# A change to a kernel

A Trainium2 kernel in Tile for eight cores. Each change is traced through the code before it is run; then its result is given, and at the end why.

## The inputs

From the reference program:

~~~python
kernel_name = 'mk_decoder_postln_d1_seqx_r4_56c701'
~~~

The reference program's inputs, by name, type and shape, before any split over the cores:

~~~text
x: bfloat16 [1, 2048, 256]
ctx_1024: bfloat16 [1, 1601, 256]
L0_attn_Wq: bfloat16 [64, 256]
L0_attn_Wk: bfloat16 [64, 256]
L0_attn_Wv: bfloat16 [64, 256]
L0_attn_Wo: bfloat16 [256, 64]
L0_xattn_Wq: bfloat16 [256, 1024]
L0_xattn_Wkv: bfloat16 [256, 2048]
L0_xattn_Wout: bfloat16 [1024, 256]
L0_xattn_bout: bfloat16 [256]
L0_ffn_w1_w: bfloat16 [1024, 256]
L0_ffn_w1_s: bfloat16 [1024]
L0_ffn_w2_w: bfloat16 [1024, 256]
L0_ffn_w2_s: bfloat16 [1024]
L0_ffn_h1_w: bfloat16 [1024, 1024]
L0_ffn_h1_s: bfloat16 [1024]
L0_ffn_h2_w: bfloat16 [1024, 1024]
L0_ffn_h2_s: bfloat16 [1024]
L0_ffn_w3_w: bfloat16 [256, 1024]
L0_ffn_w3_s: bfloat16 [256]
~~~

## The kernel

This version passes the check below.

~~~python
import numpy as np
import concourse.bass as bass
import concourse.tile as tile
from concourse import mybir
from concourse.expressions import smin
from concourse.libnrt import ArmIdentity, get_dma_mask_from_physical
BF = mybir.dt.bfloat16
F32 = mybir.dt.float32
AF = mybir.ActivationFunctionType
OP = mybir.AluOpType
ET = mybir.EngineType
AX = ("core_a", "core_b", "hbm")
NCTX = 1601
D = 256
H = 1024
ROWS = 256
CORES = 128
def _bf16(v):
    b = (int(np.float32(v).view(np.uint32)) + 0x8000) & 0xFFFF0000
    return float(np.uint32(b).view(np.float32))
EDEN = (_bf16(1e-6), _bf16(1e-6 - _bf16(1e-6)))
def input_shard_spec():
    return {"x": (None, AX, None), "L0_xattn_Wkv": (AX, None)}
def _table():
    t = np.zeros((8, 16), np.float32)
    for r in range(8):
        t[r, 0:8] = np.arange(8) < r
        t[r, 8] = -float(256 * r - min(256 * r, NCTX - 256))
        t[r, 9] = float(NCTX - 256 * r)
    return t
def kernel(tc, ins, outs):
    nc = tc.nc
    out = outs[0]
    x, ctx = ins["x"], ins["ctx_1024"]
    wq, wk, wv, wo = (ins["L0_attn_W" + c] for c in "qkvo")
    xwkv, xwout, xbout = ins["L0_xattn_Wkv"], ins["L0_xattn_Wout"], ins["L0_xattn_bout"]
    w1, w2, h1, h2, w3 = (ins["L0_ffn_%s_w" % n] for n in ("w1", "w2", "h1", "h2", "w3"))
    s1, s2, sh1, sh2, s3 = (ins["L0_ffn_%s_s" % n] for n in ("w1", "w2", "h1", "h2", "w3"))
    dep_sync = mybir.DependencyInfo(mybir.DependencyClass.Sync, mybir.DependencyReason.DATA)
    table = nc.inline_tensor(_table(), name="rank_table")
    with (
        tc.sbuf_pool(name="sb", bufs=1) as sb,
        tc.psum_pool(name="ps", bufs=1) as pp,
        tc.manual_schedule(engines={ET.PE, ET.Activation, ET.DVE, ET.Pool, ET.SP}),
    ):
        def bank(i, name, dt=F32):
            return pp.tile([128, 512 if dt == F32 else 1024], dt, name=name, tag="b%d" % i, bufs=1)
        def T(shape, dt, name, **kw):
            return sb.tile(shape, dt, name=name, **kw)
        def transpose(dst, src, n=128):
            nc.tensor.transpose(dst, src, ident[:, 0:n])
        dif = T([128, 2, ROWS], F32, "dif")
        nc.gpsimd.iota(dif[:], pattern=[[-128, 2], [1, ROWS]], base=0, channel_multiplier=-1,
                       allow_small_or_imprecise_dtypes=True)
        xo = T([128, 2, D], BF, "xo")
        nc.sync.dma_start(out=xo[:], in_=x[0].rearrange("(j p) d -> p j d", p=128))
        wn = T([128, 3, D], BF, "wn")
        for i, w in enumerate((wk, wv, wq)):
            nc.sync.dma_start(out=wn[0:64, i, :], in_=w[:, :])
        xwv = T([32, H], BF, "xwv")
        nc.gpsimd.dma_start(out=xwv[:], in_=xwkv[:, H : 2 * H])
        xwo = T([128, 8, D], BF, "xwo")
        def load_xwo(eng, a, b):
            eng.dma_start(out=xwo[:, a:b, :], in_=xwout[a * 128 : b * 128, :].rearrange("(b p) d -> p b d", p=128))
        load_xwo(nc.gpsimd, 0, 2)
        load_xwo(nc.gpsimd, 2, 4)
        load_xwo(nc.sync, 4, 8)
        won = T([128, 2, 128], BF, "won")
        nc.sync.dma_start(out=won[:, :, 0:64], in_=wo[:, :].rearrange("(j p) k -> p j k", p=128))
        win = [T([128, 8, D], BF, "win%d" % i) for i in range(2)]
        def load_win(i, a, b):
            return nc.sync.dma_start(out=win[i][:, a:b, :], in_=(w1, w2)[i][a * 128 : b * 128, :].rearrange(
                "(b p) d -> p b d", p=128))
        load_win(0, 0, 2)
        zt = T([128, 512], BF, "zt")
        nc.vector.memset(zt[:], 0.0)
        eps = T([128, 1], F32, "eps")
        nc.vector.memset(eps[:], 1e-5)
        junk = T([128, 1], F32, "junk")
        nc.scalar.activation(junk[:], eps[:], AF.Exp)
        pid = nc.scalar.partition_id()
        tab = T([128, 16], F32, "tab")
        nc.scalar.dma_start(out=tab[:], in_=table[bass.ds(pid, 1), :].to_broadcast([128, 16]))
        ctxa = T([128, 2, D], BF, "ctxa")
        nc.scalar.dma_start(out=ctxa[:], in_=ctx[0, bass.ds(smin(pid * 256, NCTX - 256), 256), :].rearrange(
            "(j p) d -> p j d", p=128))
        nc.vector.memset(wn[64:128], 0.0)
        ident = T([128, 128], BF, "ident")
        nc.vector.tensor_scalar(ident[:], dif[:, 0, 0:128], 0.0, None, op0=OP.is_equal)
        kf = T([128, 2, 128], BF, "kf")
        nc.vector.memset(kf[:, :, 64:128], 0.0)
        vo = T([128, 2, 65], BF, "vo")
        nc.vector.memset(vo[:, :, 64:65], 1.0)
        c128 = T([128, 128], BF, "c128")
        nc.vector.memset(c128[:], 1.0 / 128)
        ones = T([128, 128], BF, "ones")
        nc.vector.memset(ones[:], 1.0)
        nc.vector.memset(won[:, :, 64:128], 0.0)
        xwvT = T([128, 384], BF, "xwvT")
        nc.vector.memset(xwvT[:, 256:384], 0.0)
        qT = T([128, ROWS], BF, "qT")
        nc.vector.memset(qT[64:128, :], 0.0)
        imask = T([128, 8, 128], BF, "imask")
        nc.vector.memset(imask[:], 0.0)
        ex = T([128, 8, 66], BF, "ex")
        nc.vector.memset(ex[64:128, :, :], 0.0)
        bo = T([128, D], BF, "bo")
        nc.vector.memset(bo[:], 0.0)
        scn = T([128, 128], BF, "scn")
        nc.vector.memset(scn[:], 0.0)
        woT = T([65, D + 1], BF, "woT")
        eden = T([128, D + 1], BF, "eden")
        tri = T([128, 128], BF, "tri")
        mhalf = T([128, 1], F32, "mhalf")
        nc.gpsimd.memset(mhalf[:], -0.5)
        nc.sync.dma_start(out=bo[0:1, :], in_=xbout[None, :])
        exc = T([128, 8, 2], BF, "exc")
        M = T([128, 2, D], BF, "M")
        every = [T([128, 8, D], BF, "every%d" % j) for j in range(2)]
        pw = bank(7, "pw")
        def warm(n, cols=128):
            for _ in range(n):
                nc.tensor.matmul(pw[:, 0:cols], zt[:, 0:128], zt[:, 0:cols], start=True, stop=True)
        with tc.collective(
            replica_groups=[list(range(8))], shared_outs=[ex[:], exc[:], M[:]], sems=3
        ) as cc:
            warm(4, 512)
            warm(1)
            xoT = T([128, 2, ROWS], BF, "xoT")
            wT = T([128, 3, 2, 64], BF, "wT")
            px_ = [bank(k, "px_%d" % k, BF) for k in range(2)]
            pwT = [bank(2 + i, "pwT%d" % i, BF) for i in range(3)]
            def wtrans(i):
                for k in range(2):
                    transpose(pwT[i][:, k * 64 : k * 64 + 64], wn[:, i, k * 128 : k * 128 + 128], 64)
                nc.scalar.copy(wT[:, i].rearrange("p k c -> p (k c)"), pwT[i][:, 0:128])
            for k in range(2):
                for j in range(2):
                    transpose(px_[k][:, j * 128 : j * 128 + 128], xo[:, j, k * 128 : k * 128 + 128])
                nc.vector.tensor_copy(xoT[:, k, :], px_[k][:, 0:256])
            wtrans(0)
            warm(2, 176)
            wtrans(1)
            pk, pv = bank(5, "pk"), bank(6, "pv")
            for j in range(2):
                o = pk[:, j * 64 : j * 64 + 64]
                nc.tensor.matmul(o, c128[:], ones[:, 0:64], start=True, stop=False)
                for k in range(2):
                    nc.tensor.matmul(o, xoT[:, k, j * 128 : j * 128 + 128], wT[:, 0, k, :],
                                     start=False, stop=(k == 1))
            warm(1, 160)
            ke = T([128, 128], F32, "ke")
            nc.scalar.activation(ke[:], pk[:, 0:128], AF.Exp, bias=-1.0)
            for j in range(2):
                for k in range(2):
                    nc.tensor.matmul(pv[:, j * 64 : j * 64 + 64], xoT[:, k, j * 128 : j * 128 + 128],
                                     wT[:, 1, k, :], start=(k == 0), stop=(k == 1))
            nc.vector.memset(eden[:], 0.0)
            nc.vector.memset(eden[0:2, D : D + 1], EDEN[1])
            nc.vector.memset(eden[0:1, D : D + 1], EDEN[0])
            nc.vector.memset(woT[:], 0.0)
            nc.vector.memset(woT[64:65, D : D + 1], 1.0)
            nc.scalar.copy(vo[:, :, 0:64], pv[:, 0:128].rearrange("p (j c) -> p j c", j=2))
            nc.vector.scalar_tensor_tensor(kf[:, :, 0:64], ke[:].rearrange("p (j c) -> p j c", j=2), 1.0,
                                           pk[:, 0:128].rearrange("p (j c) -> p j c", j=2),
                                           op0=OP.min, op1=OP.max)
            wtrans(2)
            pS = bank(2, "pS")
            for j in range(2):
                nc.tensor.matmul(pS[:, 0:65], kf[:, j, :], vo[:, j, :], start=(j == 0), stop=(j == 1))
            pxw = bank(3, "pxw", BF)
            for ib in range(8):
                nc.tensor.transpose(pxw[:, ib * 32 : ib * 32 + 32], xwv[:, ib * 128 : ib * 128 + 128],
                                    ident[0:32, 0:32])
            nc.scalar.copy(xwvT[:, 0:256], pxw[:, 0:256])
            rm = T([128, 2], BF, "rm")
            nc.vector.tensor_scalar(rm[:], dif[:, :, 0], tab[:, 8:9], None, op0=OP.is_le)
            pay = T([64, 66], BF, "pay")
            nc.gpsimd.memset(pay[:], 0.0)
            paid = nc.vector.tensor_copy(pay[:, 0:65], pS[0:64, 0:65])
            nc.vector.tensor_scalar(tri[:], dif[:, 0, 0:128], 0.0, None, op0=OP.is_ge)
            sel = T([128, 2, ROWS], BF, "sel")
            nc.vector.tensor_scalar(sel[:], dif[:], tab[:, 8:9], None, op0=OP.is_equal)
            nc.gpsimd.tensor_tensor(imask[:, :, 0:64], ident[:, 0:64].unsqueeze(1).to_broadcast([128, 8, 64]),
                                    tab[:, 0:8].unsqueeze(2).to_broadcast([128, 8, 64]), op=OP.mult)
            cc.remote_dma_broadcast_einops(ex[0:64], pay[:], remote_sem=cc.sems[0], repeat="R p f -> S p R f")
            cc.wait_inc(cc.sems[0], 16, acquire=[ex[:]])
            def behind(load, inst):
                tc.add_manual_dep(load.ins, inst.ins.name, dep_sync, reason="the send goes first")
            behind(load_win(1, 0, 4), paid)
            load_win(0, 2, 4)
            for i, w in enumerate((s1, s2, sh1, sh2)):
                nc.sync.dma_start(out=scn[8 * i : 8 * i + 8, :], in_=w.rearrange("(b p) -> b p", p=128))
            pq = [bank(j, "pq%d" % j) for j in range(2)]
            qe = [T([64, 128], F32, "qe%d" % j) for j in range(2)]
            for j in range(2):
                o = pq[j][0:64, 0:128]
                nc.tensor.matmul(o, c128[:, 0:64], ones[:], start=True, stop=False)
                for k in range(2):
                    nc.tensor.matmul(o, wT[:, 2, k, :], xoT[:, k, j * 128 : j * 128 + 128],
                                     start=False, stop=(k == 1))
                nc.scalar.activation(qe[j][:], pq[j][0:64, 0:128], AF.Exp, bias=-1.0)
            nc.scalar.activation(junk[:], eps[:], AF.Sqrt)
            pkT = bank(4, "pkT", BF)
            for j in range(2):
                transpose(pkT[:, j * 128 : j * 128 + 128], kf[:, j, :])
            kT = T([128, ROWS], BF, "kT")
            for j in range(2):
                nc.vector.scalar_tensor_tensor(qT[0:64, j * 128 : j * 128 + 128], qe[j][:], 1.0,
                                               pq[j][0:64, 0:128], op0=OP.min, op1=OP.max)
            nc.vector.tensor_copy(kT[:], pkT[:, 0:256])
            cperm = ctxa[:].rearrange("p j (c b) -> p j b c", b=2)
            pc = bank(1, "pc")
            ctxT = T([128, 2, 2, ROWS], BF, "ctxT")
            def pc_mm(b):
                for j in range(2):
                    nc.tensor.matmul(pc[:, b * 256 : b * 256 + 256], cperm[:, j, b], sel[:, j, :],
                                     start=(j == 0), stop=(j == 1))
            psum_c = bank(6, "psum_c")
            for b in range(2):
                for j in range(2):
                    nc.tensor.matmul(psum_c[:, b : b + 1], cperm[:, j, b], rm[:, j : j + 1],
                                     start=(j == 0), stop=(j == 1))
            payc = T([128, 2], BF, "payc")
            nc.vector.tensor_copy(payc[:], psum_c[:, 0:2])
            cc.remote_dma_broadcast_einops(exc[:], payc[:], remote_sem=cc.sems[1], repeat="R p f -> S p R f")
            cc.wait_inc(cc.sems[1], 16, acquire=[exc[:]])
            pM = bank(3, "pM")
            def m_rows(bs):
                for ib in bs:
                    nc.tensor.matmul(pM[:, 0:256], xwvT[:, ib * 32 : ib * 32 + 128], xwo[:, ib, :],
                                     start=(ib == 0), stop=(ib == 7))
            m_rows(range(0, 6))
            thr = T([128, 1], F32, "thr")
            nc.vector.tensor_tensor(thr[:], tab[:, 9:10], dif[:, 0, 0:1], op=OP.add)
            late = T([128, ROWS], BF, "late")
            nc.vector.tensor_scalar(late[:], dif[:, 0, :], thr[:], None, op0=OP.is_ge)
            pwo = bank(2, "pwo", BF)
            for j in range(2):
                transpose(pwo[:, j * 128 : j * 128 + 128], won[:, j, :])
            nc.vector.tensor_copy(woT[0:64, 0:D], pwo[0:64, 0:D])
            pa0, pa1 = bank(5, "pa0"), bank(0, "pa1")
            aT = T([128, 3, 128], BF, "aT")
            nc.tensor.matmul(pa0[:, 0:128], kT[:, 0:128], qT[:, 0:128], start=True, stop=True)
            nc.tensor.matmul(pa1[:, 0:128], kT[:, 0:128], qT[:, 128:256], start=True, stop=True)
            nc.tensor.matmul(pa1[:, 128:256], kT[:, 128:256], qT[:, 128:256], start=True, stop=True)
            nc.vector.tensor_tensor(aT[:, 0, :], pa0[:, 0:128], tri[:], op=OP.mult)
            pP = bank(4, "pP")
            for r in range(8):
                nc.tensor.matmul(pP[:, 0:65], imask[:, r, :], ex[:, r, 0:65], start=(r == 0), stop=(r == 7))
            m_rows(range(6, 8))
            mine = T([32, D], BF, "mine")
            mined = nc.scalar.copy(mine[:], pM[0:32, 0:256])
            S = T([128, 65], BF, "S")
            nc.vector.tensor_copy(S[:], pP[:, 0:65])
            nc.vector.tensor_copy(aT[:, 1, :], pa1[:, 0:128])
            nc.vector.tensor_tensor(aT[:, 2, :], pa1[:, 128:256], tri[:], op=OP.mult)
            pc_mm(0)
            pc_mm(1)
            nc.scalar.copy(ctxT[:, 0], pc[:, 0:512].rearrange("p (b s) -> p b s", b=2))
            banks_w = {(0, 0): 2, (1, 0): 1, (0, 1): 6, (1, 1): 5, (0, 2): 2, (1, 2): 1, (0, 3): 6, (1, 3): 5}
            w1T = T([128, 2, H], BF, "w1T")
            w2T = T([128, 2, H], BF, "w2T")
            def glu_weights(i, q, out_dve=False, by=nc.vector.tensor_copy):
                p = bank(banks_w[i, q], "pww", BF)
                for k in range(2):
                    for o in range(2):
                        transpose(p[:, k * 256 + o * 128 : k * 256 + o * 128 + 128],
                                  win[i][:, 2 * q + o, k * 128 : k * 128 + 128])
                args = (w1T, w2T)[i][:, :, q * 256 : q * 256 + 256], p[:, 0:512].rearrange("p (k o) -> p k o", k=2)
                if out_dve:
                    return lambda: by(*args)
                nc.scalar.copy(*args)
            pn = [bank((6, 5)[j], "pn%d" % j) for j in range(2)]
            po = [bank((4, 0)[j], "po%d" % j) for j in range(2)]
            def eden_mm(j):
                nc.tensor.matmul(po[j][:, 0 : D + 1], ones[:], eden[:], start=True, stop=False)
            nc.tensor.matmul(pn[0][0:65, 0:128], S[:], qT[:, 0:128], start=True, stop=False)
            nc.tensor.matmul(pn[0][0:65, 0:128], vo[:, 0, :], aT[:, 0, :], start=False, stop=True)
            eden_mm(0)
            glu_weights(0, 0)
            nc.tensor.matmul(pn[1][0:65, 0:128], S[:], qT[:, 128:256], start=True, stop=False)
            for t in range(2):
                nc.tensor.matmul(pn[1][0:65, 0:128], vo[:, t, :], aT[:, 1 + t, :], start=False, stop=(t == 1))
            meanT = T([128, 2], F32, "meanT")
            nT = [T([65, 128], BF, "nT%d" % j) for j in range(2)]
            eden_mm(1)
            for j in range(2):
                nc.vector.tensor_copy(nT[j][:], pn[j][0:65, 0:128])
                if j == 0:
                    nc.vector.tensor_reduce(meanT[:], exc[:].rearrange("p r c -> p c r"),
                                            axis=mybir.AxisListType.X, op=OP.add)
                nc.tensor.matmul(po[j][:, 0 : D + 1], nT[j][:], woT[:], start=False, stop=True)
            cc.remote_dma_broadcast_einops(M[:], mine[:], remote_sem=cc.sems[2],
                                           repeat="R (q b) d -> S (R q) b d", sizes={"b": 2})
            cc.wait_inc(cc.sems[2], 16, acquire=[M[:]])
        behind(load_win(0, 4, 8), mined)
        load_win(1, 4, 8)
        s3b = T([128, D], BF, "s3b")
        nc.sync.dma_start(out=s3b[:], in_=s3[None, :].to_broadcast([128, D]))
        h1T = T([128, 8, H], BF, "h1T")
        h2T = T([128, 8, H], BF, "h2T")
        w3T = T([128, 8, D], BF, "w3T")
        for w, wT_, a, b in ((h1, h1T, 0, 256), (h1, h1T, 256, 512), (h1, h1T, 512, 1024),
                             (h2, h2T, 0, 512), (h2, h2T, 512, 1024)):
            nc.sync.dma_start_transpose(out=wT_[:, :, a:b], in_=w[a:b, :])
        nc.sync.dma_start_transpose(out=w3T[:], in_=w3[:, :])
        def mean_rows():
            for b in range(2):
                nc.gpsimd.tensor_scalar(ctxT[:, 1, b, :], late[:], meanT[:, b : b + 1], 1.0 / NCTX,
                                        op0=OP.mult, op1=OP.mult)
        x1 = [T([128, D], F32, "x1_%d" % j) for j in range(2)]
        z = [T([128, D], BF, "z%d" % j) for j in range(2)]
        x2 = T([128, 2, D], BF, "x2")
        x2T = T([128, 2, ROWS], BF, "x2T")
        e1, rs = ([T([128, 1], F32, "%s%d" % (n, j)) for j in range(2)] for n in ("e1", "rs"))
        mv, st = {}, {}
        def bn_st(src, tag):
            st[tag] = T([128, 6], F32, tag + "st")
            nc.vector.bn_stats(st[tag][:], src)
        def bn_ag(tag):
            mv[tag] = T([128, 2], F32, tag + "mv")
            nc.vector.bn_aggr(mv[tag][:], st[tag][:])
            return mv[tag][:, 1:2]
        def bn(src, tag, between=None):
            bn_st(src, tag)
            if between:
                between()
            return bn_ag(tag)
        def rsqrt_pool(dst, var, add):
            nc.vector.tensor_scalar(dst[:], var, add, None, op0=OP.add)
            nc.gpsimd.tensor_tensor(dst[:], dst[:], mhalf[:], op=OP.pow)
        def x1_(j):
            nc.vector.scalar_tensor_tensor(x1[j][:], xo[:, j, :], po[j][:, D : D + 1], po[j][:, 0:D],
                                           op0=OP.mult, op1=OP.add)
        def e1_(j):
            nc.scalar.activation(e1[j][:], po[j][:, D : D + 1], AF.Square, scale=float(np.sqrt(1e-5)))
        def z_(j):
            nc.vector.scalar_tensor_tensor(z[j][:], x1[j][:], rs[j][:], px[j][:, 0:256], op0=OP.mult, op1=OP.add)
        def x2_(j):
            nc.vector.tensor_scalar(x2[:, j, :], z[j][:], mv["b%d" % j][:, 0:1], rs[j][:],
                                    op0=OP.subtract, op1=OP.mult)
        def x2T_(j, b, act):
            js = slice(j * 128, j * 128 + 128)
            pt = bank(b, "pt%d" % j, BF)
            for k in range(2):
                transpose(pt[:, k * 128 : k * 128 + 128], x2[:, j, k * 128 : k * 128 + 128])
            (nc.scalar.copy if act else nc.vector.tensor_copy)(x2T[:, :, js], pt[:, 0:256].rearrange("p (k s) -> p k s", k=2))
        px = [bank(3, "px0"), bank(4, "px1")]
        def px_mm(j, h):
            if h == 0:
                nc.tensor.matmul(px[j][:, 0:256], ones[:], bo[:], start=True, stop=False)
            for b in range(2):
                nc.tensor.matmul(px[j][:, 0:256], ctxT[:, h, b, j * 128 : j * 128 + 128], M[:, b, :],
                                 start=False, stop=(h == 1 and b == 1))
        mean_rows()
        x1_(0)
        e1_(0)
        va = bn(x1[0][:], "a0")
        glu_weights(1, 0)
        nc.scalar.activation(rs[0][:], va, AF.Sqrt, bias=e1[0][:])
        glu_weights(0, 1)
        px_mm(0, 0)
        px_mm(0, 1)
        x1_(1)
        e1_(1)
        glu_weights(1, 1)
        px_mm(1, 0)
        px_mm(1, 1)
        nc.vector.reciprocal(rs[0][:], rs[0][:])
        z_(0)
        bn_st(x1[1][:], "a1")
        bn_st(z[0][:], "b0")
        nc.scalar.activation(rs[1][:], bn_ag("a1"), AF.Sqrt, bias=e1[1][:])
        nc.scalar.activation(rs[0][:], bn_ag("b0"), AF.Sqrt, bias=eps[:])
        glu_weights(0, 2)
        glu_weights(1, 2)
        psc = bank(0, "psc", BF)
        transpose(psc[:, 0:32], scn[:], 32)
        sc = T([128, 32], F32, "sc")
        nc.scalar.copy(sc[:], psc[:, 0:32])
        out03 = glu_weights(0, 3, True, nc.scalar.copy)
        out13 = glu_weights(1, 3, True)
        nc.vector.reciprocal(rs[1][:], rs[1][:])
        nc.vector.reciprocal(rs[0][:], rs[0][:])
        x2_(0)
        z_(1)
        warm(6, 256)
        x2T_(0, 3, True)
        bn_st(z[1][:], "b1")
        out03()
        nc.scalar.activation(rs[1][:], bn_ag("b1"), AF.Sqrt, bias=eps[:])
        nc.scalar.activation(junk[:], eps[:], AF.Silu)
        out13()
        nc.vector.reciprocal(rs[1][:], rs[1][:])
        x2_(1)
        order = [0, 4, 2, 1, 6, 5, 3, 7]
        def nb():
            order.append(order.pop(0))
            return order[-1]
        ha = T([128, 8, ROWS], BF, "ha")
        hb = T([128, 8, ROWS], BF, "hb")
        hc = T([128, 8, ROWS], BF, "hc")
        def glu_mm(os, s, between=None):
            ps = [bank(nb(), "pg%d" % i) for i in range(2)]
            at = {o: slice(n * 128, n * 128 + 128) for n, o in enumerate(os)}
            for o in os:
                if between and o == os[-2]:
                    between()
                for p, wT_ in zip(ps, (w1T, w2T)):
                    for k in range(2):
                        nc.tensor.matmul(p[:, at[o]], wT_[:, k, o * 128 : o * 128 + 128],
                                         x2T[:, k, s], start=(k == 0), stop=(k == 1))
            def finish():
                for o in os:
                    sg = T([128, 128], F32, "sg", tag="sg", bufs=8)
                    nc.scalar.activation(sg[:], ps[0][:, at[o]], AF.Silu, scale=sc[:, o : o + 1])
                    nc.vector.scalar_tensor_tensor(ha[:, o, s], ps[1][:, at[o]], sc[:, 8 + o : 9 + o], sg[:],
                                                   op0=OP.mult, op1=OP.mult)
            return finish
        def hidden_mm(ph, wT_, src, o, s):
            for k in range(8):
                nc.tensor.matmul(ph, wT_[:, k, o * 128 : o * 128 + 128], src[:, k, s], start=(k == 0), stop=(k == 7))
        def hidden_out(ph, dst, so, o, s):
            nc.scalar.activation(dst[:, o, s], ph, AF.Gelu, scale=sc[:, so + o : so + o + 1])
        def hidden(wT_, src, dst, so, os, s):
            for o in os:
                ph = bank(nb(), "ph")[:, 0 : s.stop - s.start]
                hidden_mm(ph, wT_, src, o, s)
                hidden_out(ph, dst, so, o, s)
        def last(cc, j):
            py = bank(nb(), "py")[:, 0:256]
            nc.tensor.matmul(py, ident[:], x2[:, j, :], start=True, stop=False)
            for k in range(8):
                nc.tensor.matmul(py, hc[:, k, j * 128 : j * 128 + 128], w3T[:, k, :], start=False, stop=(k == 7))
            r3 = T([128, 1], F32, "r3%d" % j)
            var = bn(py, "c%d" % j)
            if j:
                nc.scalar.activation(r3[:], var, AF.Sqrt, bias=eps[:])
                nc.vector.reciprocal(r3[:], r3[:])
            else:
                rsqrt_pool(r3, var, 1e-5)
            y = every[j][:, 0, :] if j else T([128, D], BF, "y")[:]
            nc.vector.tensor_scalar(y, py, mv["c%d" % j][:, 0:1], r3[:], op0=OP.subtract, op1=OP.mult)
            if j == 0:
                cc.remote_dma_broadcast_einops(every[j][:], y, remote_sem=cc.sems[j], repeat="R p f -> S p R f")
                cc.wait_inc(cc.sems[j], 16, acquire=[every[j][:]])
            else:
                nc.scalar.dma_start(out=out[0].rearrange("(r j p) d -> j p r d", r=8, p=128)[j][:, 0, :], in_=y)
                gather(cc, cc.sems[j], every[j])
            rows = out[0].rearrange("(r j p) d -> j p r d", r=8, p=128)[j]
            if j == 0:
                nc.sync.dma_start(out=rows, in_=every[j][:])
            else:
                nc.sync.dma_start(out=rows[:, 1:8, :], in_=every[j][:, 1:8, :])
        def gather(cc, sem, dst):
            where = {ArmIdentity(k, n=CORES).logical: ArmIdentity(k, n=CORES).pa for k in range(CORES)}
            for arm in tc.SwitchCoreId([ET.Pool], n=CORES):
                rank = arm.logical % 8
                root = where[arm.logical - rank]
                if rank == 0:
                    peers = [where[arm.logical + r] for r in range(1, 8)]
                    cc.wait_inc(sem, sum(get_dma_mask_from_physical(p.phys, root.phys).bit_count() for p in peers),
                                acquire=[dst[:]])
                else:
                    cc.remote_dma(dst[:, rank, :], dst[:, 0, :], remote_sem=sem, pid=root.pnc, routing_id=root.rid,
                                  dma_engine_mask=get_dma_mask_from_physical(arm.pa.phys, root.phys))
        half = [slice(0, 128), slice(128, 256)]
        g0 = [glu_mm(range(4), half[0]), glu_mm(range(4, 8), half[0], lambda: x2T_(1, 7, False))]
        for g in range(2):
            g0[g]()
            g0.append(glu_mm(range(4 * g, 4 * g + 4), half[1]))
        for g in range(2):
            g0[2 + g]()
        hidden(h1T, ha, hb, 16, range(8), half[0])
        hidden(h1T, ha, hb, 16, range(8), half[1])
        nc.vector.memset(every[1][:, 1:8, :], 0.0)
        nc.vector.tensor_tensor(w3T[:], w3T[:], s3b[:].unsqueeze(1).to_broadcast([128, 8, D]), op=OP.mult)
        with tc.collective(
            replica_groups=[list(range(8))], shared_outs=[every[0][:], every[1][:]], sems=2
        ) as cc:
            hidden(h2T, hb, hc, 24, range(8), half[0])
            last(cc, 0)
            hidden(h2T, hb, hc, 24, range(8), half[1])
            nc.scalar.activation(junk[:], eps[:], AF.Sqrt)
            last(cc, 1)
~~~

## The check

Each version is built for the chip and then run in the instruction-level simulator with its race detector on. The run must end, and the outputs must be finite and agree with the reference within bounds. A version can fail by a data race, a semaphore race, a deadlock, NaN or inf, wrong values, a read of memory that it has not written, or a refusal by the build. The simulator fills memory that was never written with NaN and refuses most reads of bytes that still belong to an earlier tile. Tile gives a tile its slot at its first write; tiles of one tag take their slots in the order in which the code first writes them, while other ready work may be reordered; a deadlock over slots is found when the kernel is built.

## Change 1, to the kernel above

~~~diff
--- before.py
+++ after.py
@@ -72,6 +72,7 @@
             return nc.sync.dma_start(out=win[i][:, a:b, :], in_=(w1, w2)[i][a * 128 : b * 128, :].rearrange(
                 "(b p) d -> p b d", p=128))
         load_win(0, 0, 2)
+        load_win(1, 0, 2)
         zt = T([128, 512], BF, "zt")
         nc.vector.memset(zt[:], 0.0)
         eps = T([128, 1], F32, "eps")
@@ -82,8 +83,6 @@
         tab = T([128, 16], F32, "tab")
         nc.scalar.dma_start(out=tab[:], in_=table[bass.ds(pid, 1), :].to_broadcast([128, 16]))
         ctxa = T([128, 2, D], BF, "ctxa")
-        nc.scalar.dma_start(out=ctxa[:], in_=ctx[0, bass.ds(smin(pid * 256, NCTX - 256), 256), :].rearrange(
-            "(j p) d -> p j d", p=128))
         nc.vector.memset(wn[64:128], 0.0)
         ident = T([128, 128], BF, "ident")
         nc.vector.tensor_scalar(ident[:], dif[:, 0, 0:128], 0.0, None, op0=OP.is_equal)
@@ -139,6 +138,8 @@
                     transpose(px_[k][:, j * 128 : j * 128 + 128], xo[:, j, k * 128 : k * 128 + 128])
                 nc.vector.tensor_copy(xoT[:, k, :], px_[k][:, 0:256])
             wtrans(0)
+            nc.scalar.dma_start(out=ctxa[:], in_=ctx[0, bass.ds(smin(pid * 256, NCTX - 256), 256), :].rearrange(
+                "(j p) d -> p j d", p=128))
             warm(2, 176)
             wtrans(1)
             pk, pv = bank(5, "pk"), bank(6, "pv")
@@ -165,14 +166,14 @@
                                            pk[:, 0:128].rearrange("p (j c) -> p j c", j=2),
                                            op0=OP.min, op1=OP.max)
             wtrans(2)
-            pS = bank(2, "pS")
-            for j in range(2):
-                nc.tensor.matmul(pS[:, 0:65], kf[:, j, :], vo[:, j, :], start=(j == 0), stop=(j == 1))
             pxw = bank(3, "pxw", BF)
             for ib in range(8):
                 nc.tensor.transpose(pxw[:, ib * 32 : ib * 32 + 32], xwv[:, ib * 128 : ib * 128 + 128],
                                     ident[0:32, 0:32])
             nc.scalar.copy(xwvT[:, 0:256], pxw[:, 0:256])
+            pS = bank(2, "pS")
+            for j in range(2):
+                nc.tensor.matmul(pS[:, 0:65], kf[:, j, :], vo[:, j, :], start=(j == 0), stop=(j == 1))
             rm = T([128, 2], BF, "rm")
             nc.vector.tensor_scalar(rm[:], dif[:, :, 0], tab[:, 8:9], None, op0=OP.is_le)
             pay = T([64, 66], BF, "pay")
@@ -187,10 +188,11 @@
             cc.wait_inc(cc.sems[0], 16, acquire=[ex[:]])
             def behind(load, inst):
                 tc.add_manual_dep(load.ins, inst.ins.name, dep_sync, reason="the send goes first")
-            behind(load_win(1, 0, 4), paid)
-            load_win(0, 2, 4)
-            for i, w in enumerate((s1, s2, sh1, sh2)):
-                nc.sync.dma_start(out=scn[8 * i : 8 * i + 8, :], in_=w.rearrange("(b p) -> b p", p=128))
+            pM = bank(3, "pM")
+            def m_rows(bs):
+                for ib in bs:
+                    nc.tensor.matmul(pM[:, 0:256], xwvT[:, ib * 32 : ib * 32 + 128], xwo[:, ib, :],
+                                     start=(ib == 0), stop=(ib == 7))
             pq = [bank(j, "pq%d" % j) for j in range(2)]
             qe = [T([64, 128], F32, "qe%d" % j) for j in range(2)]
             for j in range(2):
@@ -201,6 +203,7 @@
                                      start=False, stop=(k == 1))
                 nc.scalar.activation(qe[j][:], pq[j][0:64, 0:128], AF.Exp, bias=-1.0)
             nc.scalar.activation(junk[:], eps[:], AF.Sqrt)
+            m_rows(range(0, 8))
             pkT = bank(4, "pkT", BF)
             for j in range(2):
                 transpose(pkT[:, j * 128 : j * 128 + 128], kf[:, j, :])
@@ -209,6 +212,15 @@
                 nc.vector.scalar_tensor_tensor(qT[0:64, j * 128 : j * 128 + 128], qe[j][:], 1.0,
                                                pq[j][0:64, 0:128], op0=OP.min, op1=OP.max)
             nc.vector.tensor_copy(kT[:], pkT[:, 0:256])
+            mine = T([32, D], BF, "mine")
+            mined = nc.vector.tensor_copy(mine[:], pM[0:32, 0:256])
+            cc.remote_dma_broadcast_einops(M[:], mine[:], remote_sem=cc.sems[2],
+                                           repeat="R (q b) d -> S (R q) b d", sizes={"b": 2})
+            cc.wait_inc(cc.sems[2], 16, acquire=[M[:]])
+            for i in range(2):
+                behind(load_win(i, 2, 4), mined)
+            for i, w in enumerate((s1, s2, sh1, sh2)):
+                nc.sync.dma_start(out=scn[8 * i : 8 * i + 8, :], in_=w.rearrange("(b p) -> b p", p=128))
             cperm = ctxa[:].rearrange("p j (c b) -> p j b c", b=2)
             pc = bank(1, "pc")
             ctxT = T([128, 2, 2, ROWS], BF, "ctxT")
@@ -225,16 +237,10 @@
             nc.vector.tensor_copy(payc[:], psum_c[:, 0:2])
             cc.remote_dma_broadcast_einops(exc[:], payc[:], remote_sem=cc.sems[1], repeat="R p f -> S p R f")
             cc.wait_inc(cc.sems[1], 16, acquire=[exc[:]])
-            pM = bank(3, "pM")
-            def m_rows(bs):
-                for ib in bs:
-                    nc.tensor.matmul(pM[:, 0:256], xwvT[:, ib * 32 : ib * 32 + 128], xwo[:, ib, :],
-                                     start=(ib == 0), stop=(ib == 7))
-            m_rows(range(0, 6))
             thr = T([128, 1], F32, "thr")
             nc.vector.tensor_tensor(thr[:], tab[:, 9:10], dif[:, 0, 0:1], op=OP.add)
             late = T([128, ROWS], BF, "late")
-            nc.vector.tensor_scalar(late[:], dif[:, 0, :], thr[:], None, op0=OP.is_ge)
+            nc.gpsimd.tensor_scalar(late[:], dif[:, 0, :], thr[:], None, op0=OP.is_ge)
             pwo = bank(2, "pwo", BF)
             for j in range(2):
                 transpose(pwo[:, j * 128 : j * 128 + 128], won[:, j, :])
@@ -248,9 +254,6 @@
             pP = bank(4, "pP")
             for r in range(8):
                 nc.tensor.matmul(pP[:, 0:65], imask[:, r, :], ex[:, r, 0:65], start=(r == 0), stop=(r == 7))
-            m_rows(range(6, 8))
-            mine = T([32, D], BF, "mine")
-            mined = nc.scalar.copy(mine[:], pM[0:32, 0:256])
             S = T([128, 65], BF, "S")
             nc.vector.tensor_copy(S[:], pP[:, 0:65])
             nc.vector.tensor_copy(aT[:, 1, :], pa1[:, 0:128])
@@ -291,17 +294,13 @@
                     nc.vector.tensor_reduce(meanT[:], exc[:].rearrange("p r c -> p c r"),
                                             axis=mybir.AxisListType.X, op=OP.add)
                 nc.tensor.matmul(po[j][:, 0 : D + 1], nT[j][:], woT[:], start=False, stop=True)
-            cc.remote_dma_broadcast_einops(M[:], mine[:], remote_sem=cc.sems[2],
-                                           repeat="R (q b) d -> S (R q) b d", sizes={"b": 2})
-            cc.wait_inc(cc.sems[2], 16, acquire=[M[:]])
-        behind(load_win(0, 4, 8), mined)
-        load_win(1, 4, 8)
         s3b = T([128, D], BF, "s3b")
         nc.sync.dma_start(out=s3b[:], in_=s3[None, :].to_broadcast([128, D]))
         h1T = T([128, 8, H], BF, "h1T")
         h2T = T([128, 8, H], BF, "h2T")
         w3T = T([128, 8, D], BF, "w3T")
-        for w, wT_, a, b in ((h1, h1T, 0, 256), (h1, h1T, 256, 512), (h1, h1T, 512, 1024),
+        for w, wT_, a, b in ((w1, w1T, 512, 768), (w2, w2T, 512, 768), (w1, w1T, 768, 1024), (w2, w2T, 768, 1024),
+                             (h1, h1T, 0, 256), (h1, h1T, 256, 512), (h1, h1T, 512, 1024),
                              (h2, h2T, 0, 512), (h2, h2T, 512, 1024)):
             nc.sync.dma_start_transpose(out=wT_[:, :, a:b], in_=w[a:b, :])
         nc.sync.dma_start_transpose(out=w3T[:], in_=w3[:, :])
@@ -310,10 +309,11 @@
                 nc.gpsimd.tensor_scalar(ctxT[:, 1, b, :], late[:], meanT[:, b : b + 1], 1.0 / NCTX,
                                         op0=OP.mult, op1=OP.mult)
         x1 = [T([128, D], F32, "x1_%d" % j) for j in range(2)]
-        z = [T([128, D], BF, "z%d" % j) for j in range(2)]
+        z = [T([128, D], F32, "z%d" % j) for j in range(2)]
         x2 = T([128, 2, D], BF, "x2")
         x2T = T([128, 2, ROWS], BF, "x2T")
-        e1, rs = ([T([128, 1], F32, "%s%d" % (n, j)) for j in range(2)] for n in ("e1", "rs"))
+        e1, rs, sg, sg2, cv, v, g, av, mw = ([T([128, 1], F32, "%s%d" % (n, j)) for j in range(2)] for n in (
+            "e1", "rs", "sg1", "sg2", "cv", "v", "g", "av", "mw"))
         mv, st = {}, {}
         def bn_st(src, tag):
             st[tag] = T([128, 6], F32, tag + "st")
@@ -335,11 +335,27 @@
                                            op0=OP.mult, op1=OP.add)
         def e1_(j):
             nc.scalar.activation(e1[j][:], po[j][:, D : D + 1], AF.Square, scale=float(np.sqrt(1e-5)))
-        def z_(j):
-            nc.vector.scalar_tensor_tensor(z[j][:], x1[j][:], rs[j][:], px[j][:, 0:256], op0=OP.mult, op1=OP.add)
+        def px_stats(j):
+            bn_st(px[j][:, 0:256], "p%d" % j)
+            bn_ag("p%d" % j)
+            nc.vector.tensor_scalar(g[j][:], mv["p%d" % j][:, 1:2], 1e-5, None, op0=OP.add)
+        def sigma(j):
+            nc.scalar.activation(sg[j][:], mv["a%d" % j][:, 1:2], AF.Sqrt, bias=e1[j][:])
+            nc.scalar.activation(sg2[j][:], sg[j][:], AF.Copy, scale=2.0 / D)
+        def cov(j):
+            a = mv["a%d" % j]
+            nc.vector.tensor_tensor(v[j][:], a[:, 1:2], e1[j][:], op=OP.add)
+            nc.vector.scalar_tensor_tensor(z[j][:], x1[j][:], a[:, 0:1], px[j][:, 0:256], op0=OP.subtract,
+                                           op1=OP.mult, accum_out=cv[j][:])
+            nc.vector.scalar_tensor_tensor(av[j][:], v[j][:], g[j][:], a[:, 1:2], op0=OP.mult, op1=OP.add)
+        def sigma2(j):
+            nc.scalar.activation(rs[j][:], cv[j][:], AF.Sqrt, scale=sg2[j][:], bias=av[j][:])
+            nc.scalar.activation(mw[j][:], mv["p%d" % j][:, 0:1], AF.Identity, scale=sg[j][:],
+                                 bias=mv["a%d" % j][:, 0:1])
         def x2_(j):
-            nc.vector.tensor_scalar(x2[:, j, :], z[j][:], mv["b%d" % j][:, 0:1], rs[j][:],
-                                    op0=OP.subtract, op1=OP.mult)
+            nc.vector.scalar_tensor_tensor(z[j][:], px[j][:, 0:256], sg[j][:], x1[j][:], op0=OP.mult, op1=OP.add)
+            nc.vector.reciprocal(rs[j][:], rs[j][:])
+            nc.vector.tensor_scalar(x2[:, j, :], z[j][:], mw[j][:], rs[j][:], op0=OP.subtract, op1=OP.mult)
         def x2T_(j, b, act):
             js = slice(j * 128, j * 128 + 128)
             pt = bank(b, "pt%d" % j, BF)
@@ -354,45 +370,35 @@
                 nc.tensor.matmul(px[j][:, 0:256], ctxT[:, h, b, j * 128 : j * 128 + 128], M[:, b, :],
                                  start=False, stop=(h == 1 and b == 1))
         mean_rows()
+        px_mm(0, 0)
+        px_mm(0, 1)
+        px_stats(0)
         x1_(0)
         e1_(0)
-        va = bn(x1[0][:], "a0")
-        glu_weights(1, 0)
-        nc.scalar.activation(rs[0][:], va, AF.Sqrt, bias=e1[0][:])
-        glu_weights(0, 1)
-        px_mm(0, 0)
-        px_mm(0, 1)
-        x1_(1)
-        e1_(1)
-        glu_weights(1, 1)
+        bn(x1[0][:], "a0")
+        sigma(0)
         px_mm(1, 0)
         px_mm(1, 1)
-        nc.vector.reciprocal(rs[0][:], rs[0][:])
-        z_(0)
-        bn_st(x1[1][:], "a1")
-        bn_st(z[0][:], "b0")
-        nc.scalar.activation(rs[1][:], bn_ag("a1"), AF.Sqrt, bias=e1[1][:])
-        nc.scalar.activation(rs[0][:], bn_ag("b0"), AF.Sqrt, bias=eps[:])
-        glu_weights(0, 2)
-        glu_weights(1, 2)
+        glu_weights(1, 0)
+        cov(0)
+        sigma2(0)
+        glu_weights(0, 1)
+        glu_weights(1, 1)
         psc = bank(0, "psc", BF)
         transpose(psc[:, 0:32], scn[:], 32)
         sc = T([128, 32], F32, "sc")
         nc.scalar.copy(sc[:], psc[:, 0:32])
-        out03 = glu_weights(0, 3, True, nc.scalar.copy)
-        out13 = glu_weights(1, 3, True)
-        nc.vector.reciprocal(rs[1][:], rs[1][:])
-        nc.vector.reciprocal(rs[0][:], rs[0][:])
         x2_(0)
-        z_(1)
         warm(6, 256)
         x2T_(0, 3, True)
-        bn_st(z[1][:], "b1")
-        out03()
-        nc.scalar.activation(rs[1][:], bn_ag("b1"), AF.Sqrt, bias=eps[:])
+        x1_(1)
+        e1_(1)
+        bn(x1[1][:], "a1")
+        sigma(1)
+        px_stats(1)
+        cov(1)
+        sigma2(1)
         nc.scalar.activation(junk[:], eps[:], AF.Silu)
-        out13()
-        nc.vector.reciprocal(rs[1][:], rs[1][:])
         x2_(1)
         order = [0, 4, 2, 1, 6, 5, 3, 7]
         def nb():
~~~

### Trace

1. The hunks in order.
 - Head: `load_win(1, 0, 2)` is added on SP, and the `ctxa` load on ACT moves behind `wtrans(0)`.
 - `pS` (bank 2) goes behind `pxw` (bank 3).
 - `pM` (bank 3), `m_rows(range(0, 8))`, `mine` and the send on `cc.sems[2]` move ahead of the `payc` send on `cc.sems[1]`. `mined` becomes a DVE copy.
 - `late` moves to Pool.
 - `load_win(i, 2, 4)` goes behind `mined`. Rows 4 to 8 of `win` are no longer loaded.
 - `w1T` and `w2T` columns 512:1024 come from `dma_start_transpose`.
 - `z` becomes F32; nine families of [128, 1] tiles exist; `px_stats`, `sigma`, `cov` and `sigma2` appear.
 - The middle section is reordered: `px_mm`, `glu_weights`, `psc` (bank 0), `x1_(1)`, `e1_(1)`. Four `glu_weights` calls go.

2. Loads at the head. `win[1]` blocks 0:2 are written by the new load, and blocks 2:4 of both by `behind(load_win(i, 2, 4), mined)`. The readers left are q = 0 and q = 1, which touch blocks `2 * q + o` = 0..3. Nothing reads blocks 4..7. `ctxa` is first read through `cperm` in `psum_c`, well after the moved DMA, and `pid` exists earlier. These close.

3. Does bank 3 hold? Up to the GLU matmuls, its order of first writes is `pwT[1]`, `pxw`, `pM`, `px0`, `pt0`. `pwT[1]` is last read in `wtrans(1)`, `pxw` by `nc.scalar.copy(xwvT[:, 0:256], pxw[:, 0:256])`, and `pM` by `mined`. Every read stands before the next tile's write. At ib = 0 the slice of `xwvT` is 0:128, at ib = 3 it is 96:224, at ib = 7 it is 224:352. All lie inside 0:384, filled by the copy and the memset of 256:384. `start` is true at ib = 0 alone, so the sum is intact, with no other group in that bank.

4. Does `pS` now clash in bank 2? `pwT[0]` was read in `wtrans(0)`; the next user, `pwo`, comes after `paid` has read `pS`. Bank 2 is clean.

5. Sends. Each core now goes through sems 0, 2, 1 in the same order, one send before each wait, and each semaphore still meets one wait of 16. `M` is read first by `px_mm`, after `cc.wait_inc(cc.sems[2], 16, acquire=[M[:]])`. SP holds the `win` loads until `mined`, and `mined` needs `xwo` 4:8, queued earlier on SP, so there is no circle. `late` takes SBUF operands only, which Pool can reach; `thr` is written just before it.

6. Transposing loads. For (w1, 512, 768) the input is [256, 256] and the output [128, 2, 256], with the same index meaning as `h1T`: element [p, k, o] is row o, column k·128 + p. That equals what `glu_weights` stored. The PE path covers 0:512 and the DMAs cover 512:768 and 768:1024, so w1T and w2T are whole. All these transposes issue from SP, one stream, which meets the Trainium skill's DMA rule that two transposing streams must not overlap.

7. Arithmetic of the new norm. The old z was x1/σ + px, with variance plus 1e-5. The new code forms x1 + σ·px, whose variance is va + σ²·vp + 2σ·cov. `av` is (va + e1)(vp + 1e-5) + va, and `cv` times `2.0 / D` times σ adds the covariance. `mw` is σ·mean(px) + mean(x1). The scaled epsilon is σ²·1e-5, as it should be. Every tile here is written before its read: `g` in `px_stats`, `sg` in `sigma`, `cv` and `av` in `cov`. The later `for g in range(2)` rebinds `g` only after the last `cov`, and the `sg` in `finish` is local. Each DVE instruction reads at most one PSUM tensor.

8. Bank 4: `po[0]`, then `px1`. `x1_(0)` and `e1_(0)` read `po[0]` before `px_mm(1, 0)` in the text. PE waits for them, and they need only work placed earlier. `x1_(0)` follows `px_stats(0)`, which needs `px_mm(0, 1)`, ahead on PE. Released properly.

9. Bank 0: `po[1]`, then `psc`. `po = [bank((4, 0)[j], ...)]` puts `po[1]` in b0, and `psc = bank(0, "psc", BF)` takes the same tag with `bufs=1`. Who reads `po[1]` last? `x1_(1)` reads `po[1][:, D : D + 1]` and `po[1][:, 0:D]`; `e1_(1)` reads `po[1][:, D : D + 1]`. Before the change both stood ahead of `psc`. Now the text is: `transpose(psc[:, 0:32], scn[:], 32)`, `nc.scalar.copy(sc[:], psc[:, 0:32])`, `x2_(0)`, `warm`, `x2T_(0, 3, True)`, then `x1_(1)` and `e1_(1)`.

10. Can `psc` get its slot anyway? Tile gives the slot at the first write, the PE transpose, which must wait until all accessors of `po[1]` are finished. `x1_(1)` is on DVE after `x2_(0)`, whose inputs do not need `psc` when `sigma2(0)` is ahead on ACT; that half could run. `e1_(1)` is `nc.scalar.activation`, on ACT, behind the `sc` copy. The kernel lists PE, Activation and DVE in `tc.manual_schedule`, so ACT keeps the written order.

11. The circle: the PE transpose into `psc` waits for `e1_(1)`; `e1_(1)` sits behind the `sc` copy on ACT; the `sc` copy reads `psc` and waits for that transpose. A second link runs the same way: the ACT copy in `x2T_(0, 3, True)` needs PE transposes queued behind the blocked one and also precedes `e1_(1)`. No line lets `po[1]` be freed otherwise, since bank 0 has a single slot.

12. The remaining banks: `pww` uses 2, 1, 6 and 5; banks 6 and 5 carry `pn`, already copied to `nT`. `pt0` in bank 3 follows the last `px[0]` read in `x2_(0)`. These close.

13. Weighing: the sends, loads and algebra hold. The one fault is the slot cycle on bank 0, which no timing avoids under the written per-engine order. The forecast is a deadlock over slots, reported when the kernel is built. The small remaining doubt is whether the manual schedule could hoist `e1_(1)` past the `sc` copy.

Verdict before the run: it deadlocks (chance of passing: 4 in 100).

### Result

The version deadlocked.

~~~text
concourse.bass_interp.DeadlockException: Deadlock detected!
Tile psc_446 (needed by I-447, InstMatmult from kernel.py::51) is waiting for a slot of tag 'b0' of pool 'ps' (bufs=1); all of that tag's slots are held by po1_335.
If the tiles on a line above must be live at the same time, raise bufs= for their tag or give some of them another tag.
Core 0, ins I-449, InstTensorCopy from kernel.py::390 deadlocked waiting for instruction I-447, InstMatmult from kernel.py::51 to complete in instruction I-449
Core 0, ins I-453, InstMatmult from kernel.py::122 deadlocked waiting for instruction I-447, InstMatmult from kernel.py::51 to start in instruction I-453
Core 0, ins I-454, InstMatmult from kernel.py::122 deadlocked waiting for instruction I-453, InstMatmult from kernel.py::122 to start in instruction I-454
Core 0, ins I-455, InstMatmult from kernel.py::122 deadlocked waiting for instruction I-454, InstMatmult from kernel.py::122 to start in instruction I-455
Core 0, ins I-460, InstMatmult from kernel.py::51 deadlocked waiting for instruction I-458, InstMatmult from kernel.py::122 to start in instruction I-460
Core 0, ins I-461, InstMatmult from kernel.py::51 deadlocked waiting for instruction I-460, InstMatmult from kernel.py::51 to start in instruction I-461
Core 0, ins I-462, InstTensorCopy from kernel.py::364 deadlocked waiting for instruction I-460, InstMatmult from kernels/tile_o
~~~

## Trying a fix

Steps 9 to 11 found it: `psc_446`, needed by I-447, waits for `b0`, held by `po1_335`; I-449 is likely the `sc` copy ahead of `e1_(1)` on ACT. `psc` needs a bank already released. Bank 2 is, after `glu_weights(0, 0)`, and the new order stays.

~~~diff
--- before.py
+++ after.py
@@ -385,5 +385,5 @@
         glu_weights(0, 1)
         glu_weights(1, 1)
-        psc = bank(0, "psc", BF)
+        psc = bank(2, "psc", BF)
         transpose(psc[:, 0:32], scn[:], 32)
         sc = T([128, 32], F32, "sc")
~~~

The previous tile of bank 2 is the `pww` of `glu_weights(0, 0)`, whose ACT copy stands well before the `psc` transpose. The next is a `pg` tile, first written after the `sc` copy. Bank 0 then goes from `po[1]` to `pg0`, behind `x1_(1)` and `e1_(1)`, which need none of that later PE work. The risk left is a race or numerical fault that the build deadlock hid; the variance algebra recounts correctly, so it weighs little. Chance of passing: 87 in 100.

The patched version passed the check.

The run confirms that the slot cycle is gone and that the moved sends, transposing loads and new norm pass together; no hunk was tested alone, and the patched version was not run on a chip. The patch cures the fault and keeps the whole change. In return, the `psc` transpose waits for the ACT copy of `glu_weights(0, 0)`. Placing the transpose and `sc` copy below `e1_(1)` would also break the circle.

## Why change 1 failed

A tile takes a single-slot tag only after every access to its holder is done, and `tc.manual_schedule` keeps the written order of each engine that it lists. The message shows the first rule at work: tag `b0` has `bufs=1`, and `psc_446` waits because `po1_335` holds that slot. The second is the kernel's own setting. In the first passing kernel `x1_(1)` and `e1_(1)` stood above `psc`, so no reader of `po[1]` was queued behind a consumer of `psc`.

On a chip. The build stops while the instructions are being ordered, so no program exists and nothing reaches a chip.

The trace in hindsight. Steps 9 to 11 decided it, and they hold. The visible part of the message does not list `e1_(1)`, so that link rests on the code's order. Step 13's doubt, whether the schedule could hoist `e1_(1)` past the `sc` copy, is settled: it did not. The trace named no second fault, and the patched version, which differs from the failing one only in the bank of `psc`, supports its closing of the loads, sends and new norm in the simulator.

To carry over. When readers of a tile are moved later in a manually scheduled kernel, check every tile of the same single-slot tag whose first write comes after the holder's and before the readers' new place. If a moved reader must wait for that first write, through its operands, through the written order of its engine or through a chain of both, the slot can never be released. Here the chain is one consumer of the new tile, ahead of a moved reader on ACT.
